# A change to a kernel

A Trainium2 kernel in Tile for eight cores. Each change is traced through the code before it is run; then its result is given, and at the end why.

## The inputs

From the reference program:

~~~python
kernel_name = 'mk_metaformer_d1_conv_nchw256_r4_a75ec5'
_drawn_inputs = setup_float32
def setup_float32(seed: int=0):
    np.random.seed(seed)
    _w = jnp.asarray
    def _rec_inputs():
        import jax
        import jax.numpy as jnp
        _gk = jax.random.key(0)
        x = 7.22e-05 + 1 * jax.random.normal(jax.random.fold_in(_gk, 1), (8, 64, 16, 16), jnp.float32)
        return x
    x = _rec_inputs()
    def _L0_conv_setup():
        import jax, jax.numpy as jnp
        import numpy as np
        key = jax.random.key(0)
        ks = jax.random.split(key, 7)
        B, C, H, W = (8, 64, 16, 16)
        Ck, Cv, Co = (32, 32, 64)
        s = lambda fan_in: 1.0 / np.sqrt(fan_in)
        return {'x': jax.random.normal(ks[0], (B, C, H, W), dtype=jnp.float32), 'w_kq': jax.random.normal(ks[1], (Ck, C), dtype=jnp.float32) * s(C), 'b_kq': jax.random.normal(ks[2], (Ck,), dtype=jnp.float32) * s(C), 'w_v': jax.random.normal(ks[3], (Cv, C), dtype=jnp.float32) * s(C), 'b_v': jax.random.normal(ks[4], (Cv,), dtype=jnp.float32) * s(C), 'w_o': jax.random.normal(ks[5], (Co, Cv), dtype=jnp.float32) * s(Cv), 'b_o': jax.random.normal(ks[6], (Co,), dtype=jnp.float32) * s(Cv)}
    _L0_conv_all = _L0_conv_setup()
    _L0_conv_in = {k: v for k, v in _L0_conv_all.items() if k in ('w_kq', 'b_kq', 'w_v', 'b_v', 'w_o', 'b_o')}
    del _L0_conv_all
    def _L0_ffn_setup():
        import jax, jax.numpy as jnp
        import numpy as np
        N_EXPERTS = 8
        TOP_K = 2
        key = jax.random.key(0)
        ks = jax.random.split(key, 5)
        B, T, C, E, H = (8, 512, 64, 8, 682)
        scale = 1.0 / np.sqrt(C)
        return {'x': jax.random.normal(ks[0], (B, T, C), dtype=jnp.float32), 'router_w': jax.random.normal(ks[1], (E, C), dtype=jnp.float32) * scale, 'w1': jax.random.normal(ks[2], (E, H, C), dtype=jnp.float32) * scale, 'w2': jax.random.normal(ks[3], (E, C, H), dtype=jnp.float32) * (1.0 / np.sqrt(H)), 'w3': jax.random.normal(ks[4], (E, H, C), dtype=jnp.float32) * scale}
    _L0_ffn_all = _L0_ffn_setup()
    _L0_ffn_in = {k: v for k, v in _L0_ffn_all.items() if k in ('router_w', 'w1', 'w2', 'w3')}
    del _L0_ffn_all
    return {'x': x, 'L0_conv_w_kq': _L0_conv_in['w_kq'], 'L0_conv_b_kq': _L0_conv_in['b_kq'], 'L0_conv_w_v': _L0_conv_in['w_v'], 'L0_conv_b_v': _L0_conv_in['b_v'], 'L0_conv_w_o': _L0_conv_in['w_o'], 'L0_conv_b_o': _L0_conv_in['b_o'], 'L0_ffn_router_w': _L0_ffn_in['router_w'], 'L0_ffn_w1': _L0_ffn_in['w1'], 'L0_ffn_w2': _L0_ffn_in['w2'], 'L0_ffn_w3': _L0_ffn_in['w3']}
def setup_float32(seed=0):
    import zlib
    import numpy as np
    out = dict(_drawn_inputs(seed))
    spreads = {}
    factors = {'L0_conv_b_kq': 4.796}
    for name, (base, spread) in spreads.items():
        noise = np.random.default_rng([zlib.crc32(name.encode()), seed]).standard_normal(out[name].shape)
        drawn = base * np.exp(spread * noise) if base else spread * noise
        out[name] = jnp.asarray(drawn.astype(out[name].dtype))
    for name, factor in factors.items():
        out[name] = (out[name] * factor).astype(out[name].dtype)
    return out
def setup_inputs():
    return {k: jnp.asarray(v).astype(jnp.bfloat16) for k, v in setup_float32(0).items()}
~~~

## The kernel

This version passes the check below.

~~~python
import itertools
from concourse import mybir
BANK = 2048
F32 = mybir.dt.float32
BF = mybir.dt.bfloat16
ACT = mybir.ActivationFunctionType
OP = mybir.AluOpType
AX = mybir.AxisListType
ENG = mybir.EngineType
NE = 8
NM = 5
MAIN = 640
REM = 42
BASE0 = 0
CORES = ("core_a", "core_b", "hbm")
def input_shard_spec():
    return {
        "x": (CORES, None, None, None),
        "L0_ffn_w1": (CORES, None, None),
        "L0_ffn_w2": (CORES, None, None),
        "L0_ffn_w3": (CORES, None, None),
    }
def kernel(tc, ins, outs):
    nc = tc.nc
    ins = {k: v[tuple(slice(None) for _ in v.shape)] for k, v in ins.items()}
    out = outs[0][:, :, :, :]
    with tc.sbuf_pool(name="sb", bufs=1) as sb:
        wall = [
            sb.tile([128, NE, 384], BF, name="w13a"),
            sb.tile([128, NE, 448], BF, name="w13b"),
            sb.tile([128, NE, 384], BF, name="w2all"),
        ]
        every = sb.tile([64, NE, 256], BF, name="every")
        with tc.collective(
            replica_groups=[list(range(8))], shared_outs=[w[:] for w in wall] + [every[:]], sems=4
        ) as cc:
            with tc.manual_schedule(engines={ENG.PE, ENG.Activation, ENG.DVE, ENG.SP, ENG.Pool}):
                _body(tc, nc, sb, ins, out, cc, wall, every)
CAP = 128
def _body(tc, nc, sb, ins, out, cc, wall, every):
    x = ins["x"].rearrange("b c h w -> (b c) (h w)")
    w1, w3, w2 = (ins["L0_ffn_" + k].rearrange("e r c -> (e r) c") for k in ("w1", "w3", "w2"))
    def bcast(k, dst, src):
        inc = cc.remote_dma_broadcast_einops(dst, src, remote_sem=cc.sems[k], repeat="R p f -> S p R f")
        cc.wait_inc(cc.sems[k], inc, acquire=[dst])
    def T(shape, dtype, name):
        return sb.tile(shape, dtype, name=name)
    def Z(r, cols, dtype, name):
        t = T([128, cols], dtype, name)
        for a, b in {32: ((32, 64), (64, 128)), 64: ((64, 128),), 0: ((0, 128),)}[r]:
            nc.vector.memset(t[a:b, :], 0.0)
        return t
    ones2 = T([128, 256], BF, "ones2")
    nc.vector.memset(ones2[:], 1.0)
    xs = Z(64, 256, BF, "xs")
    nc.sync.dma_start(out=xs[0:64, :], in_=x)
    wkq = Z(32, 64, BF, "wkq")
    nc.scalar.dma_start(out=wkq[0:32, :], in_=ins["L0_conv_w_kq"])
    bkq = T([32, 1], BF, "bkq")
    bv = T([32, 1], BF, "bv")
    mean64 = T([128, 1], BF, "mean64")
    nc.vector.memset(mean64[:], 1.0 / 64)
    sq, xc = Z(64, 256, BF, "sq"), Z(64, 256, BF, "xc")
    wkqT = Z(64, 32, BF, "wkqT")
    cen = Z(64, 64, BF, "cen")
    w13n = [T([128, NM * 64], BF, f"wn{s}") for s in range(2)]
    w13r = [T([128, 64], BF, f"wr{s}") for s in range(2)]
    for s in range(2):
        nc.vector.memset(w13r[s][:], 0.0)
    woT = Z(0, 64, BF, "woT")
    bvb = Z(0, 128, BF, "bvb")
    nc.vector.memset(bvb[32:33, :], 1.0)
    bkb = Z(0, 128, BF, "bkb")
    wv, wo, rw, n2 = Z(0, 64, BF, "wv"), Z(64, 32, BF, "wo"), Z(0, 64, BF, "rw"), Z(0, 704, BF, "n2")
    for s, w in enumerate((w1, w3)):
        nc.sync.dma_start(out=w13n[s][:], in_=w[0:MAIN].rearrange("(p m) c -> p (m c)", p=128))
    for s, w in enumerate((w1, w3)):
        nc.sync.dma_start(out=w13r[s][0:REM, :], in_=w[MAIN:682])
    nc.sync.dma_start(out=woT[32:33, :], in_=ins["L0_conv_b_o"].unsqueeze(0))
    ident = T([128, 128], BF, "ident")
    nc.gpsimd.affine_select(
        out=ident[:], in_=ones2[:, 0:128], pattern=[[-1, 128]], compare_op=OP.is_equal, fill=0.0, base=0, channel_multiplier=1
    )
    nc.gpsimd.dma_start(out=bkq[:], in_=ins["L0_conv_b_kq"].unsqueeze(1))
    nc.gpsimd.dma_start(out=bv[:], in_=ins["L0_conv_b_v"].unsqueeze(1))
    nc.gpsimd.dma_start(out=wo[0:64, :], in_=ins["L0_conv_w_o"])
    nc.gpsimd.dma_start(out=wv[0:32, :], in_=ins["L0_conv_w_v"])
    nc.gpsimd.dma_start(out=rw[0:8, :], in_=ins["L0_ffn_router_w"])
    nc.gpsimd.dma_start(out=n2[0:64, 0:682], in_=w2)
    tri = T([128, 128], BF, "tri")
    nc.gpsimd.affine_select(
        out=tri[:], in_=ones2[:, 0:128], pattern=[[1, 128]], compare_op=OP.is_ge, fill=0.0, base=0, channel_multiplier=-1
    )
    slot = T([128, 2 * CAP], BF, "slot")
    nc.gpsimd.iota(slot[:], pattern=[[1, 2 * CAP]], base=1, channel_multiplier=0, allow_small_or_imprecise_dtypes=True)
    ident32 = T([128, 128], F32, "ident32")
    nc.gpsimd.tensor_copy(ident32[:], ident[:])
    w2r = T([128, NE, 64], BF, "w2r")
    nc.gpsimd.memset(w2r[:], 0.0)
    nc.gpsimd.memset(wall[1][:, :, 0:64], 0.0)
    nc.scalar.preload_act_table_set("natural_log_exp_and_others")
    eps6 = T([128, 1], F32, "eps6")
    nc.vector.memset(eps6[:], 1e-6)
    eps5 = T([128, 1], F32, "eps5")
    nc.vector.memset(eps5[:], 1e-5)
    t0 = Z(0, 256, BF, "t0")
    wvoT, rw0 = Z(64, 64, BF, "wvoT"), Z(64, 8, BF, "rw0")
    tT, rwT = Z(64, 256, F32, "tT"), Z(64, 8, F32, "rwT")
    nc.vector.tensor_scalar(cen[0:64, :], ident[0:64, 0:64], -1.0 / 64, None, op0=OP.add)
    wloc = [T([128, 384], BF, "l0"), T([128, 384], BF, "l1"), T([128, 384], BF, "l2")]
    class Pass:
        def __init__(self, name, base, tags):
            self.base = base
            self.P = T([128, 2, NE, CAP], BF, name + "P")
            self.PT = T([128, NE, 256], BF, name + "PT")
            self.X = T([128, NE, CAP], BF, name + "X")
            self.hs = T([128, 44, CAP], BF, name + "hs")
            self.hm = T([128, 44, CAP], BF, name + "hm")
            self.ys = T([128, NE, 64], BF, name + "ys")
            self.gs = T([128, NE], F32, name + "gs")
            self.y, self.left, self.tags = {}, {}, tags
    def wcol(e, m):
        return wall[0][:, e, 128 * m : 128 * m + 128] if m < 3 else wall[1][:, e, 128 * m - 192 : 128 * m - 64]
    units = []
    for q in range(4):
        rest = [(e, wall[1][:, e, 64 * (1 - e % 2) : 192 - 64 * (e % 2)], w2r[:, e, :]) for e in (2 * q, 2 * q + 1)]
        full = [
            [(e, wcol(e, m), wall[2][:, e, 64 * m : 64 * m + 64])] for e in (2 * q, 2 * q + 1) for m in range(NM)
        ]
        units += full + [rest] if q < 3 else [rest] + full
    NG = 11
    class Psum:
        def __init__(self, pool, m):
            banks = {"h1": (0, 1), "m": m, "y": (6, 5), "o": (7,)}
            self.pool, self.turn = pool, {k: itertools.cycle(v) for k, v in banks.items()}
        def tile(self, shape, dtype, name, tag):
            return self.pool.tile(shape, dtype, name=name, offset=BANK * next(self.turn[tag]))
    def gather(ps, z, e, n, tag, copy):
        pX = ps.tile([128, n, CAP], F32, "pX", tag)
        for i in range(2):
            nc.tensor.matmul(pX[:], lhsT=tn[:, i], rhs=z.P[:, i, e : e + n, :], start=(i == 0), stop=(i == 1))
        copy(z.X[:, e : e + n, :], pX[:])
    def spread(ps, z, q, tag, copy):
        pT = ps.tile([128, 2, 2, 128], BF, "pT", tag)
        for e in range(2):
            for i in range(2):
                nc.tensor.transpose(pT[:, e, i, :], z.P[:, i, 2 * q + e, :], ident[:])
        copy(z.PT[:, 2 * q : 2 * q + 2, :], pT[:].rearrange("p a b c -> p a (b c)"))
    def hidden(ps, z, k):
        p1 = ps.tile([128, 4, CAP], F32, "p1", "h1")
        p3 = ps.tile([128, 4, CAP], F32, "p3", "m")
        for a in range(4):
            unit = units[4 * k + a]
            for n, (e, w, _) in enumerate(unit):
                fl = dict(start=(n == 0), stop=(n == len(unit) - 1))
                nc.tensor.matmul(p1[:, a, :], lhsT=w[0:64], rhs=z.X[0:64, e, :], **fl)
                nc.tensor.matmul(p3[:, a, :], lhsT=w[64:128], rhs=z.X[64:128, e, :], **fl)
        return p1, p3
    def halves(k):
        n = 2 if k == NG - 1 else 4
        return [(slice(a, a + n), slice(4 * k + a, 4 * k + a + n)) for a in range(0, 4, n)]
    def silu(z, k, p1, p3):
        for a, u in halves(k):
            nc.scalar.activation(z.hs[:, u, :], p1[:, a, :], ACT.Silu)
    def mult(z, k, p1, p3):
        for a, u in halves(k):
            nc.vector.tensor_tensor(z.hm[:, u, :], p3[:, a, :], z.hs[:, u, :], op=OP.mult)
    def gate(z, k, p1, p3):
        silu(z, k, p1, p3)
        mult(z, k, p1, p3)
    gs_of = {0: range(6), 1: range(6, 8)}
    def ymm(ps, z, k):
        for u in range(4 * k, 4 * k + 4):
            for e, _, w2s in units[u]:
                b = e // 2 if e < 6 else e
                if b not in z.y:
                    z.y[b] = ps.tile([128, 136], F32, "p_ye", z.tags[b])
                    z.left[b] = 12 if e < 6 else 6
                p, first = z.y[b], z.left[b] == (12 if e < 6 else 6)
                z.left[b] -= 1
                last = z.left[b] == 0
                if last:
                    for f in gs_of.get(b, ()):
                        for i in range(2):
                            nc.tensor.matmul(
                                p[:, 128 + f : 129 + f], lhsT=z.P[:, i, f, :], rhs=g[:, i, f : f + 1], start=False, stop=False
                            )
                o = 64 * (e % 2)
                nc.tensor.matmul(p[:, o : o + 64], lhsT=z.hm[:, u, :], rhs=w2s, start=first, stop=last)
                if not last:
                    continue
                if b in gs_of:
                    f = slice(gs_of[b][0], gs_of[b][-1] + 1)
                    nc.vector.tensor_copy(z.gs[:, f], p[:, 128 + f.start : 128 + f.stop])
                if e < 6:
                    es = slice(e - 1, e + 1)
                    nc.vector.tensor_tensor(
                        z.ys[:, es, :],
                        p[:, 0:128].rearrange("p (e c) -> p e c", e=2),
                        z.gs[:, es].unsqueeze(2).to_broadcast([128, 2, 64]),
                        op=OP.mult,
                    )
                else:
                    nc.scalar.activation(z.ys[:, e, :], p[:, o : o + 64], ACT.Copy, scale=z.gs[:, e : e + 1])
    with tc.psum_pool(name="ps1", bufs=1) as ps1:
        def pa(bank, shape, dtype=F32):
            return ps1.tile(shape, dtype, name="pa", offset=BANK * bank)
        p_w13 = pa(7, [128, 768], BF)
        def w13_transposes(s, ms):
            for m in ms:
                c = 128 * m + (128 if m > 2 else 0)
                nc.tensor.transpose(
                    p_w13[64 * s : 64 * s + 64, c : c + 128], w13n[s][:, 64 * m : 64 * m + 64], ident[:]
                )
        p_warm = pa(6, [128, 256])
        def warm(n, cols=256):
            for _ in range(n):
                nc.tensor.matmul(p_warm[:, 0:cols], lhsT=ident[:], rhs=ones2[:, 0:cols])
        warm(4)
        p_xc = pa(0, [64, 256])
        nc.tensor.matmul(p_xc[:], lhsT=cen[:], rhs=xs[:])
        p_xc2 = pa(1, [64, 256])
        nc.tensor.matmul(p_xc2[:], lhsT=cen[:], rhs=xs[:])
        nc.scalar.activation(sq[0:64, :], p_xc[:], ACT.Square)
        p_w = pa(2, [64, 32])
        nc.tensor.matmul(p_w[:], lhsT=wkq[:], rhs=ident[:, 0:32])
        warm(1)
        warm(1, 96)
        nc.vector.tensor_copy(xc[0:64, :], p_xc2[:])
        nc.vector.tensor_copy(wkqT[0:64, :], p_w[:])
        p_vT = pa(5, [128, 2])
        for i in range(2):
            nc.tensor.matmul(p_vT[:, i : i + 1], lhsT=sq[:, 128 * i : 128 * i + 128], rhs=mean64[:])
        lrT = T([128, 2], F32, "lrT")
        nc.scalar.activation(lrT[:], p_vT[:], ACT.Ln, bias=eps6[:])
        rT = T([128, 2], F32, "rT")
        nc.scalar.activation(rT[:], lrT[:], ACT.Exp, scale=-0.5)
        warm(1)
        warm(1, 64)
        p_kqT = pa(3, [128, 2, 32])
        for i in range(2):
            nc.tensor.matmul(p_kqT[:, i, :], lhsT=xc[:, 128 * i : 128 * i + 128], rhs=wkqT[:])
        kqT = T([128, 2, 32], BF, "kqT")
        nc.vector.tensor_tensor(kqT[:], p_kqT[:], rT[:].unsqueeze(2).to_broadcast([128, 2, 32]), op=OP.mult)
        nc.vector.tensor_copy(bkb[0:32, :], bkq[:].to_broadcast([32, 128]))
        w13_transposes(0, range(5))
        p_t = pa(4, [32, 256], BF)
        for i in range(2):
            nc.tensor.transpose(p_t[:, 128 * i : 128 * i + 128], kqT[:, i, :], ident[:])
        nc.vector.tensor_copy(t0[0:32, :], p_t[:])
        nc.vector.tensor_copy(bvb[0:32, :], bv[:].to_broadcast([32, 128]))
        w13_transposes(1, range(4))
        nc.scalar.copy(wloc[0][:], p_w13[:, 0:384])
        bcast(0, wall[0][:], wloc[0][:])
        p_s = [pa(i, [128, 256]) for i in range(2)]
        for i in range(2):
            nc.tensor.matmul(p_s[i][:], lhsT=t0[:, 128 * i : 128 * i + 128], rhs=t0[:], start=True, stop=False)
            nc.tensor.matmul(p_s[i][:], lhsT=bkb[:], rhs=t0[:], start=False, stop=True)
        p_sm = pa(5, [64, 128])
        nc.tensor.matmul(p_sm[0:32, 0:64], lhsT=wo[:], rhs=ident[:, 0:64])
        nc.scalar.copy(woT[0:32, :], p_sm[0:32, 0:64])
        p_v = pa(2, [64, 72])
        nc.tensor.matmul(p_v[:, 0:64], lhsT=wv[:], rhs=woT[:])
        nmx = T([128, 2], F32, "nmx")
        nc.vector.tensor_reduce(nmx[:, 0:1], p_s[0][:], axis=AX.X, op=OP.max, negate=True)
        nc.vector.tensor_copy(wvoT[0:64, :], p_v[:, 0:64])
        nc.vector.tensor_reduce(nmx[:, 1:2], p_s[1][:], axis=AX.X, op=OP.max, negate=True)
        zz = T([128, 2], F32, "zz")
        rz = T([128, 2], F32, "rz")
        et = T([128, 2, 256], BF, "et")
        eT = T([128, 2, 256], BF, "eT")
        for i in range(2):
            nc.scalar.activation(
                et[:, i, :], p_s[i][:], ACT.Exp, bias=nmx[:, i : i + 1], accum_out=zz[:, i : i + 1]
            )
        p_x = pa(4, [128, 2, 64])
        for i in range(2):
            nc.tensor.matmul(
                p_x[:, i, :], lhsT=xs[:, 128 * i : 128 * i + 128], rhs=ident[:, 0:64], start=(i == 0), stop=False
            )
        for i in range(2):
            nc.tensor.matmul(p_x[:, i, :], lhsT=bvb[:], rhs=woT[:], start=False, stop=(i == 1))
        w13_transposes(1, range(4, 5))
        for s in range(2):
            o = slice(64 * s, 64 * s + 64)
            nc.tensor.transpose(p_w13[o, 384:512], w13r[s][:], ident[:])
        p_vv = pa(3, [128, 2, 64])
        for i in range(2):
            nc.tensor.matmul(p_vv[:, i, :], lhsT=xc[:, 128 * i : 128 * i + 128], rhs=wvoT[:])
        vT = T([128, 2, 64], BF, "vT")
        nc.vector.tensor_tensor(vT[:], p_vv[:], rT[:].unsqueeze(2).to_broadcast([128, 2, 64]), op=OP.mult)
        nc.tensor.matmul(p_sm[:, 64:72], lhsT=rw[:], rhs=ident[:, 0:8])
        warm(1)
        t32 = T([128, 2, 64], F32, "t32")
        for i in range(2):
            p = pa(i, [128, 2, 128], BF)
            warm(i)
            for j in range(2):
                nc.tensor.transpose(p[:, j, :], et[:, i, 128 * j : 128 * j + 128], ident[:])
            nc.vector.tensor_copy(eT[:, i, :], p[:].rearrange("p a b -> p (a b)"))
            nc.vector.reciprocal(rz[:, i : i + 1], zz[:, i : i + 1])
        xTb = T([128, 2, 64], F32, "xTb")
        nc.scalar.copy(xTb[:], p_x[:])
        nc.scalar.copy(wloc[1][:], p_w13[:, 384:768])
        bcast(1, wall[1][:, :, 64:448], wloc[1][:])
        nc.scalar.copy(rw0[0:64, :], p_sm[:, 64:72])
        p_o = []
        for i in range(2):
            p = pa(3 + i, [128, 64])
            p_o.append(p)
            for j in range(2):
                nc.tensor.matmul(
                    p[:], lhsT=eT[:, i, 128 * j : 128 * j + 128], rhs=vT[:, j, :], start=(j == 0), stop=(j == 1)
                )
        for i in range(2):
            nc.vector.scalar_tensor_tensor(
                t32[:, i, :], p_o[i][:], rz[:, i : i + 1], xTb[:, i, :], op0=OP.mult, op1=OP.add
            )
        nc.tensor.matmul(p_v[:, 64:72], lhsT=cen[:], rhs=rw0[:])
        warm(4)
        nc.scalar.copy(rwT[0:64, :], p_v[:, 64:72])
        for i in range(2):
            p = pa(i, [64, 128])
            nc.tensor.transpose(p[:], t32[:, i, :], ident32[:])
            nc.scalar.copy(tT[0:64, 128 * i : 128 * i + 128], p[:])
        p_w2 = pa(3, [128, 384])
        for m in range(NM):
            nc.tensor.matmul(p_w2[:, 64 * m : 64 * m + 64], lhsT=n2[:, m:MAIN:NM], rhs=ident[:, 0:64])
        for h in range(2):
            nc.tensor.matmul(p_w2[64 * h : 64 * h + 64, 320:384], lhsT=n2[:, MAIN:704], rhs=ident[:, 0:64])
        st = T([128, 2, 6], F32, "st")
        mv = T([128, 2, 2], F32, "mv")
        for i in range(2):
            nc.vector.bn_stats(st[:, i, :], t32[:, i, :])
        for i in range(2):
            nc.vector.bn_aggr(mv[:, i, :], st[:, i, :])
        nm = T([128, 2], F32, "nm")
        nc.vector.tensor_scalar(nm[:], mv[:, :, 0], -1.0, None, op0=OP.mult)
        lr2 = T([128, 2], F32, "lr2")
        nc.scalar.activation(lr2[:], mv[:, :, 1], ACT.Ln, bias=eps5[:])
        rs = T([128, 2], F32, "rs")
        nc.scalar.activation(rs[:], lr2[:], ACT.Exp, scale=-0.5)
        nc.scalar.preload_act_table_set("silu_and_others")
        tn = T([128, 2, 2, 64], BF, "tn")
        for i in range(2):
            nc.gpsimd.tensor_scalar(
                tn[:, i],
                t32[:, i, :].unsqueeze(1).to_broadcast([128, 2, 64]),
                nm[:, i : i + 1],
                rs[:, i : i + 1],
                op0=OP.add,
                op1=OP.mult,
            )
        nc.scalar.copy(wloc[2][:], p_w2[:])
        bcast(2, wall[2][:], wloc[2][:])
        p_l = pa(4, [128, 2, 8])
        for i in range(2):
            nc.tensor.matmul(p_l[:, i, :], lhsT=tT[:, 128 * i : 128 * i + 128], rhs=rwT[:])
        warm(4)
        top = T([128, 2, 8], F32, "top")
        for i in range(2):
            nc.vector.max(top[:, i, :], p_l[:, i, :])
        msk = T([128, 2, 8], BF, "msk")
        nc.vector.tensor_tensor(msk[:], p_l[:], top[:, :, 1:2].to_broadcast([128, 2, 8]), op=OP.is_ge)
        p_c = pa(2, [128, 2, 8])
        nc.tensor.matmul(p_c[:, 0, :], lhsT=tri[:], rhs=msk[:, 0, :])
        nc.tensor.matmul(p_c[:, 1, :], lhsT=tri[:], rhs=msk[:, 1, :], start=True, stop=False)
        nc.tensor.matmul(p_c[:, 1, :], lhsT=ones2[:, 0:128], rhs=msk[:, 0, :], start=False, stop=True)
        p_n = pa(5, [1, 8])
        for i in range(2):
            nc.tensor.matmul(p_n[:], lhsT=ones2[:, 0:1], rhs=msk[:, i, :], start=(i == 0), stop=(i == 1))
        warm(4)
        d = T([128, 2, 8], F32, "d")
        nc.vector.tensor_tensor(d[:], p_l[:], top[:, :, 0:1].to_broadcast([128, 2, 8]), op=OP.subtract)
        nc.vector.tensor_tensor(d[:], d[:], rs[:].unsqueeze(2).to_broadcast([128, 2, 8]), op=OP.mult)
        th = T([128, 2, 8], F32, "th")
        nc.scalar.activation(th[:], d[:], ACT.Tanh, scale=0.5)
        rank = T([128, 2, 8], F32, "rank")
        nc.vector.tensor_tensor(rank[:], p_c[:], msk[:], op=OP.mult)
        one, two = Pass("a", BASE0, {0: "y", 1: "y", 2: "y", 6: "y", 7: "h1"}), Pass("b", CAP - BASE0, {0: "o", 1: "o", 2: "o", 6: "o", 7: "y"})
        def onehot(z, eng, e):
            for i in range(2):
                eng.tensor_scalar(
                    z.P[:, i, e, :], slot[:, z.base : z.base + CAP], rank[:, i, e : e + 1], None, op0=OP.is_equal
                )
        cnt = T([1, 1], mybir.dt.int32, "cnt")
        many = nc.alloc_registers("many", engines=[ENG.PE, ENG.Activation, ENG.DVE])
        load = {r.engine: r for r in many}
        early = Psum(ps1, (2, 3, 4))
        onehot(one, nc.vector, 0)
        nc.vector.tensor_reduce(cnt[:], p_n[:], axis=AX.X, op=OP.max)
        gather(early, one, 0, 1, "y", nc.scalar.copy)
        onehot(one, nc.vector, 1)
        gather(early, one, 1, 1, "y", nc.scalar.copy)
        g0 = hidden(early, one, 0)
        nc.tensor.reg_load(load[ENG.PE], cnt[0:1, 0:1])
        silu(one, 0, *g0)
        num = T([128, 2, 8], F32, "num")
        den = T([128, 2, 8], F32, "den")
        nc.gpsimd.tensor_scalar(den[:], th[:], -1.0, 1.0, op0=OP.mult, op1=OP.add)
        nc.gpsimd.tensor_scalar(num[:], th[:], 1.0, 1.0, op0=OP.mult, op1=OP.add)
        nc.vector.reciprocal(den[:], den[:])
        for e in range(2, 4):
            onehot(one, nc.vector, e)
        ee = T([128, 2, 2, 8], F32, "ee")
        nc.gpsimd.tensor_tensor(ee[:, 1], num[:], den[:], op=OP.mult)
        nc.gpsimd.tensor_tensor(ee[:, 0], ee[:, 1], msk[:], op=OP.mult)
        tr = T([128, 4, 7], F32, "tr")
        e4 = ee[:].rearrange("p a b c -> p (a b) c")
        nc.gpsimd.tensor_tensor(tr[:, :, 0:4], e4[:, :, 0:4], e4[:, :, 4:8], op=OP.add)
        nc.gpsimd.tensor_tensor(tr[:, :, 4:6], tr[:, :, 0:2], tr[:, :, 2:4], op=OP.add)
        nc.gpsimd.tensor_tensor(tr[:, :, 6], tr[:, :, 4], tr[:, :, 5], op=OP.add)
        S = T([128, 2], F32, "S")
        nc.gpsimd.tensor_scalar(S[:], tr[:, 2:4, 6], 1e-9, None, op0=OP.mult)
        nc.gpsimd.tensor_tensor(S[:], S[:], tr[:, 0:2, 6], op=OP.add)
        for h in range(2):
            o = slice(64 * h, 64 * h + 64)
            nc.gpsimd.tensor_copy(w2r[o, h::2, :], wall[2][o, h::2, 320:384])
        g = T([128, 2, 8], BF, "g")
        rS = T([128, 2], F32, "rS")
        for e in range(6, 8):
            onehot(one, nc.gpsimd, e)
        gather(early, one, 2, 2, "o", nc.scalar.copy)
        g1 = hidden(early, one, 1)
        mult(one, 0, *g0)
        onehot(one, nc.vector, 4)
        silu(one, 1, *g1)
        nc.scalar.reg_load(load[ENG.Activation], cnt[0:1, 0:1])
        mult(one, 1, *g1)
        onehot(one, nc.vector, 5)
        nc.vector.reg_load(load[ENG.DVE], cnt[0:1, 0:1])
    yo = T([64, 256], BF, "yo")
    def experts(ps2, overflows):
        def gates():
            nc.vector.reciprocal(rS[:], S[:])
            nc.vector.tensor_tensor(g[:], ee[:, 0], rS[:].unsqueeze(2).to_broadcast([128, 2, 8]), op=OP.mult)
        def overflow():
            gates()
            for e in range(NE):
                onehot(two, nc.vector, e)
            for q in range(4):
                gather(ps2, two, 2 * q, 2, "m", nc.scalar.copy)
                spread(ps2, two, q, "m", nc.scalar.copy)
            for k in range(NG):
                gate(two, k, *hidden(ps2, two, k))
                ymm(ps2, two, k)
            p_f = ps2.tile([64, 256], F32, "p_f", "h1")
            for e in range(NE):
                nc.tensor.matmul(p_f[:], lhsT=two.ys[:, e, :], rhs=two.PT[:, e, :], start=(e == 0), stop=(e == NE - 1))
            nc.vector.tensor_tensor(tT[0:64, :], tT[0:64, :], p_f[:], op=OP.add)
        def main():
            def combine(*es):
                for e in es:
                    nc.tensor.matmul(p_y[:], lhsT=one.ys[:, e, :], rhs=one.PT[:, e, :], start=(e == 0), stop=(e == NE - 1))
            cp = nc.scalar.copy
            def group(k):
                gate(one, k, *hidden(ps2, one, k))
            group(2)
            spread(ps2, one, 0, "y", cp)
            spread(ps2, one, 1, "y", nc.vector.tensor_copy)
            for k in (3, 5, 7):
                group(k)
                if k == 3:
                    gates()
                group(k + 1)
                if k < 7:
                    gather(ps2, one, k + 1, 2, "o", cp)
                else:
                    spread(ps2, one, 2, "o", cp)
                ymm(ps2, one, k - 3)
                ymm(ps2, one, k - 2)
            group(9)
            last = hidden(ps2, one, 10)
            silu(one, 10, *last)
            ymm(ps2, one, 6)
            ymm(ps2, one, 7)
            ymm(ps2, one, 8)
            spread(ps2, one, 3, "m", cp)
            mult(one, 10, *last)
            p_y = ps2.tile([64, 256], F32, "p_y", "o")
            combine(0, 1, 2, 3)
            ymm(ps2, one, 9)
            combine(4, 5)
            ymm(ps2, one, 10)
            combine(6)
            combine(7)
            nc.vector.tensor_tensor(yo[:], p_y[:], tT[0:64, :], op=OP.add)
        for z in (one, two):
            z.y.clear()
        if overflows:
            overflow()
        main()
    many = nc.snap(many, engines=[ENG.PE, ENG.Activation, ENG.DVE], donate=True, min_val=0, max_val=256)
    with tc.If(many > CAP, preferred_fallthrough_block=False) as cmp:
        with tc.psum_pool(name="ps2", bufs=1, reuse_waits="tile") as ps2:
            experts(Psum(ps2, (4, 2, 3)), True)
    with cmp.Else():
        with tc.psum_pool(name="ps3", bufs=1, reuse_waits="tile") as ps3:
            experts(Psum(ps3, (4, 2, 3)), False)
    bcast(3, every[:], yo[:])
    o4 = out.rearrange("r c h w -> c r (h w)")
    nc.sync.dma_start(out=o4, in_=every[:])
~~~

## The check

Each version is built for the chip and then run in the instruction-level simulator with its race detector on. The run must end, and the outputs must be finite and agree with the reference within bounds. A version can fail by a data race, a semaphore race, a deadlock, NaN or inf, wrong values, a read of memory that it has not written, or a refusal by the build. The simulator fills memory that was never written with NaN and refuses most reads of bytes that still belong to an earlier tile. Tile gives a tile its slot at its first write; tiles of one tag take their slots in the order in which the code first writes them, while other ready work may be reordered; a deadlock over slots is found when the kernel is built.

## Change 1, to the kernel above

~~~diff
--- before.py
+++ after.py
@@ -45,37 +45,33 @@
         cc.wait_inc(cc.sems[k], inc, acquire=[dst])
     def T(shape, dtype, name):
         return sb.tile(shape, dtype, name=name)
-    def Z(r, cols, dtype, name):
-        t = T([128, cols], dtype, name)
-        for a, b in {32: ((32, 64), (64, 128)), 64: ((64, 128),), 0: ((0, 128),)}[r]:
-            nc.vector.memset(t[a:b, :], 0.0)
+    def Z(shape, name, rows=((0, 128),)):
+        t = T(shape, BF, name)
+        for a, b in rows:
+            nc.vector.memset(t[a:b], 0.0)
         return t
     ones2 = T([128, 256], BF, "ones2")
     nc.vector.memset(ones2[:], 1.0)
-    xs = Z(64, 256, BF, "xs")
+    xs = Z([128, 256], "xs", ((64, 128),))
     nc.sync.dma_start(out=xs[0:64, :], in_=x)
-    wkq = Z(32, 64, BF, "wkq")
-    nc.scalar.dma_start(out=wkq[0:32, :], in_=ins["L0_conv_w_kq"])
+    wkq = Z([128, 128], "wkq", ((32, 64), (64, 128)))
+    nc.vector.memset(wkq[0:32, 64:128], 0.0)
+    nc.scalar.dma_start(out=wkq[0:32, 0:64], in_=ins["L0_conv_w_kq"])
+    mean64 = T([128, 1], BF, "mean64")
+    nc.vector.memset(mean64[:], 1.0 / 64)
+    cen = Z([128, 128], "cen")
     bkq = T([32, 1], BF, "bkq")
     bv = T([32, 1], BF, "bv")
-    mean64 = T([128, 1], BF, "mean64")
-    nc.vector.memset(mean64[:], 1.0 / 64)
-    sq, xc = Z(64, 256, BF, "sq"), Z(64, 256, BF, "xc")
-    wkqT = Z(64, 32, BF, "wkqT")
-    cen = Z(64, 64, BF, "cen")
-    w13n = [T([128, NM * 64], BF, f"wn{s}") for s in range(2)]
-    w13r = [T([128, 64], BF, f"wr{s}") for s in range(2)]
-    for s in range(2):
-        nc.vector.memset(w13r[s][:], 0.0)
-    woT = Z(0, 64, BF, "woT")
-    bvb = Z(0, 128, BF, "bvb")
+    w13n = T([128, 2, NM, 64], BF, "w13n")
+    w13r = Z([128, 2, 64], "w13r")
+    woT = Z([128, 64], "woT")
+    bvb = Z([128, 128], "bvb")
     nc.vector.memset(bvb[32:33, :], 1.0)
-    bkb = Z(0, 128, BF, "bkb")
-    wv, wo, rw, n2 = Z(0, 64, BF, "wv"), Z(64, 32, BF, "wo"), Z(0, 64, BF, "rw"), Z(0, 704, BF, "n2")
+    wo, wv, rw = Z([128, 128], "wo"), Z([128, 128], "wv"), Z([128, 128], "rw")
     for s, w in enumerate((w1, w3)):
-        nc.sync.dma_start(out=w13n[s][:], in_=w[0:MAIN].rearrange("(p m) c -> p (m c)", p=128))
+        nc.sync.dma_start(out=w13n[:, s], in_=w[0:MAIN].rearrange("(p m) c -> p m c", p=128))
     for s, w in enumerate((w1, w3)):
-        nc.sync.dma_start(out=w13r[s][0:REM, :], in_=w[MAIN:682])
+        nc.sync.dma_start(out=w13r[0:REM, s], in_=w[MAIN:682])
     nc.sync.dma_start(out=woT[32:33, :], in_=ins["L0_conv_b_o"].unsqueeze(0))
     ident = T([128, 128], BF, "ident")
     nc.gpsimd.affine_select(
@@ -83,9 +79,13 @@
     )
     nc.gpsimd.dma_start(out=bkq[:], in_=ins["L0_conv_b_kq"].unsqueeze(1))
     nc.gpsimd.dma_start(out=bv[:], in_=ins["L0_conv_b_v"].unsqueeze(1))
-    nc.gpsimd.dma_start(out=wo[0:64, :], in_=ins["L0_conv_w_o"])
-    nc.gpsimd.dma_start(out=wv[0:32, :], in_=ins["L0_conv_w_v"])
-    nc.gpsimd.dma_start(out=rw[0:8, :], in_=ins["L0_ffn_router_w"])
+    nc.gpsimd.dma_start(out=wo[0:64, 0:32], in_=ins["L0_conv_w_o"])
+    nc.gpsimd.dma_start(out=wv[0:32, 0:64], in_=ins["L0_conv_w_v"])
+    nc.gpsimd.dma_start(out=rw[0:8, 0:64], in_=ins["L0_ffn_router_w"])
+    nc.vector.tensor_scalar(cen[0:64, 0:64], ident[0:64, 0:64], -1.0 / 64, None, op0=OP.add)
+    kqT = Z([128, 2, 128], "kqT")
+    bkb = Z([128, 128], "bkb")
+    n2 = Z([128, 704], "n2")
     nc.gpsimd.dma_start(out=n2[0:64, 0:682], in_=w2)
     tri = T([128, 128], BF, "tri")
     nc.gpsimd.affine_select(
@@ -103,10 +103,6 @@
     nc.vector.memset(eps6[:], 1e-6)
     eps5 = T([128, 1], F32, "eps5")
     nc.vector.memset(eps5[:], 1e-5)
-    t0 = Z(0, 256, BF, "t0")
-    wvoT, rw0 = Z(64, 64, BF, "wvoT"), Z(64, 8, BF, "rw0")
-    tT, rwT = Z(64, 256, F32, "tT"), Z(64, 8, F32, "rwT")
-    nc.vector.tensor_scalar(cen[0:64, :], ident[0:64, 0:64], -1.0 / 64, None, op0=OP.add)
     wloc = [T([128, 384], BF, "l0"), T([128, 384], BF, "l1"), T([128, 384], BF, "l2")]
     class Pass:
         def __init__(self, name, base, tags):
@@ -206,28 +202,28 @@
         def pa(bank, shape, dtype=F32):
             return ps1.tile(shape, dtype, name="pa", offset=BANK * bank)
         p_w13 = pa(7, [128, 768], BF)
-        def w13_transposes(s, ms):
+        def w13_transposes(ms):
             for m in ms:
                 c = 128 * m + (128 if m > 2 else 0)
-                nc.tensor.transpose(
-                    p_w13[64 * s : 64 * s + 64, c : c + 128], w13n[s][:, 64 * m : 64 * m + 64], ident[:]
-                )
+                nc.tensor.transpose(p_w13[:, c : c + 128], w13n[:, :, m, :], ident[:])
         p_warm = pa(6, [128, 256])
         def warm(n, cols=256):
             for _ in range(n):
                 nc.tensor.matmul(p_warm[:, 0:cols], lhsT=ident[:], rhs=ones2[:, 0:cols])
         warm(4)
-        p_xc = pa(0, [64, 256])
+        p_xc = pa(0, [128, 256])
         nc.tensor.matmul(p_xc[:], lhsT=cen[:], rhs=xs[:])
-        p_xc2 = pa(1, [64, 256])
+        p_xc2 = pa(1, [128, 256])
         nc.tensor.matmul(p_xc2[:], lhsT=cen[:], rhs=xs[:])
-        nc.scalar.activation(sq[0:64, :], p_xc[:], ACT.Square)
-        p_w = pa(2, [64, 32])
+        sq = T([128, 256], BF, "sq")
+        nc.scalar.activation(sq[:], p_xc[:], ACT.Square)
+        p_w = pa(2, [128, 32])
         nc.tensor.matmul(p_w[:], lhsT=wkq[:], rhs=ident[:, 0:32])
+        xc = T([128, 256], BF, "xc")
+        nc.vector.tensor_copy(xc[:], p_xc2[:])
+        wkqT = T([128, 32], BF, "wkqT")
+        nc.vector.tensor_copy(wkqT[:], p_w[:])
         warm(1)
-        warm(1, 96)
-        nc.vector.tensor_copy(xc[0:64, :], p_xc2[:])
-        nc.vector.tensor_copy(wkqT[0:64, :], p_w[:])
         p_vT = pa(5, [128, 2])
         for i in range(2):
             nc.tensor.matmul(p_vT[:, i : i + 1], lhsT=sq[:, 128 * i : 128 * i + 128], rhs=mean64[:])
@@ -236,35 +232,38 @@
         rT = T([128, 2], F32, "rT")
         nc.scalar.activation(rT[:], lrT[:], ACT.Exp, scale=-0.5)
         warm(1)
-        warm(1, 64)
         p_kqT = pa(3, [128, 2, 32])
         for i in range(2):
             nc.tensor.matmul(p_kqT[:, i, :], lhsT=xc[:, 128 * i : 128 * i + 128], rhs=wkqT[:])
-        kqT = T([128, 2, 32], BF, "kqT")
-        nc.vector.tensor_tensor(kqT[:], p_kqT[:], rT[:].unsqueeze(2).to_broadcast([128, 2, 32]), op=OP.mult)
+        nc.vector.tensor_tensor(
+            kqT[:, :, 0:32], p_kqT[:], rT[:].unsqueeze(2).to_broadcast([128, 2, 32]), op=OP.mult
+        )
         nc.vector.tensor_copy(bkb[0:32, :], bkq[:].to_broadcast([32, 128]))
-        w13_transposes(0, range(5))
-        p_t = pa(4, [32, 256], BF)
+        w13_transposes(range(4))
+        p_t = pa(4, [128, 256], BF)
         for i in range(2):
             nc.tensor.transpose(p_t[:, 128 * i : 128 * i + 128], kqT[:, i, :], ident[:])
-        nc.vector.tensor_copy(t0[0:32, :], p_t[:])
+        t0 = T([128, 256], BF, "t0")
+        nc.vector.tensor_copy(t0[:], p_t[:])
         nc.vector.tensor_copy(bvb[0:32, :], bv[:].to_broadcast([32, 128]))
-        w13_transposes(1, range(4))
+        w13_transposes(range(4, NM))
+        nc.tensor.transpose(p_w13[:, 384:512], w13r[:].rearrange("p s c -> p (s c)"), ident[:])
         nc.scalar.copy(wloc[0][:], p_w13[:, 0:384])
         bcast(0, wall[0][:], wloc[0][:])
         p_s = [pa(i, [128, 256]) for i in range(2)]
         for i in range(2):
             nc.tensor.matmul(p_s[i][:], lhsT=t0[:, 128 * i : 128 * i + 128], rhs=t0[:], start=True, stop=False)
             nc.tensor.matmul(p_s[i][:], lhsT=bkb[:], rhs=t0[:], start=False, stop=True)
-        p_sm = pa(5, [64, 128])
-        nc.tensor.matmul(p_sm[0:32, 0:64], lhsT=wo[:], rhs=ident[:, 0:64])
+        p_sm = pa(5, [128, 72])
+        nc.tensor.matmul(p_sm[:, 0:64], lhsT=wo[:], rhs=ident[:, 0:64])
         nc.scalar.copy(woT[0:32, :], p_sm[0:32, 0:64])
-        p_v = pa(2, [64, 72])
+        p_v = pa(2, [128, 72])
         nc.tensor.matmul(p_v[:, 0:64], lhsT=wv[:], rhs=woT[:])
         nmx = T([128, 2], F32, "nmx")
-        nc.vector.tensor_reduce(nmx[:, 0:1], p_s[0][:], axis=AX.X, op=OP.max, negate=True)
-        nc.vector.tensor_copy(wvoT[0:64, :], p_v[:, 0:64])
-        nc.vector.tensor_reduce(nmx[:, 1:2], p_s[1][:], axis=AX.X, op=OP.max, negate=True)
+        for i in range(2):
+            nc.vector.tensor_reduce(nmx[:, i : i + 1], p_s[i][:], axis=AX.X, op=OP.max, negate=True)
+        wvoT = T([128, 64], BF, "wvoT")
+        nc.vector.tensor_copy(wvoT[:], p_v[:, 0:64])
         zz = T([128, 2], F32, "zz")
         rz = T([128, 2], F32, "rz")
         et = T([128, 2, 256], BF, "et")
@@ -280,10 +279,6 @@
             )
         for i in range(2):
             nc.tensor.matmul(p_x[:, i, :], lhsT=bvb[:], rhs=woT[:], start=False, stop=(i == 1))
-        w13_transposes(1, range(4, 5))
-        for s in range(2):
-            o = slice(64 * s, 64 * s + 64)
-            nc.tensor.transpose(p_w13[o, 384:512], w13r[s][:], ident[:])
         p_vv = pa(3, [128, 2, 64])
         for i in range(2):
             nc.tensor.matmul(p_vv[:, i, :], lhsT=xc[:, 128 * i : 128 * i + 128], rhs=wvoT[:])
@@ -303,7 +298,8 @@
         nc.scalar.copy(xTb[:], p_x[:])
         nc.scalar.copy(wloc[1][:], p_w13[:, 384:768])
         bcast(1, wall[1][:, :, 64:448], wloc[1][:])
-        nc.scalar.copy(rw0[0:64, :], p_sm[:, 64:72])
+        rw0 = T([128, 8], BF, "rw0")
+        nc.scalar.copy(rw0[:], p_sm[:, 64:72])
         p_o = []
         for i in range(2):
             p = pa(3 + i, [128, 64])
@@ -318,16 +314,19 @@
             )
         nc.tensor.matmul(p_v[:, 64:72], lhsT=cen[:], rhs=rw0[:])
         warm(4)
-        nc.scalar.copy(rwT[0:64, :], p_v[:, 64:72])
-        for i in range(2):
-            p = pa(i, [64, 128])
-            nc.tensor.transpose(p[:], t32[:, i, :], ident32[:])
-            nc.scalar.copy(tT[0:64, 128 * i : 128 * i + 128], p[:])
+        rwT = T([128, 8], F32, "rwT")
+        nc.scalar.copy(rwT[:], p_v[:, 64:72])
+        tT = T([128, 256], F32, "tT")
+        for i in range(2):
+            p = pa(i, [128, 128])
+            nc.tensor.transpose(p[:], t32[:, i, :].unsqueeze(1).to_broadcast([128, 2, 64]), ident32[:])
+            nc.scalar.copy(tT[:, 128 * i : 128 * i + 128], p[:])
         p_w2 = pa(3, [128, 384])
         for m in range(NM):
             nc.tensor.matmul(p_w2[:, 64 * m : 64 * m + 64], lhsT=n2[:, m:MAIN:NM], rhs=ident[:, 0:64])
-        for h in range(2):
-            nc.tensor.matmul(p_w2[64 * h : 64 * h + 64, 320:384], lhsT=n2[:, MAIN:704], rhs=ident[:, 0:64])
+        nc.tensor.matmul(
+            p_w2[:, 320:384], lhsT=n2[:, MAIN:704].unsqueeze(1).to_broadcast([128, 2, 64]), rhs=ident[:, 0:64]
+        )
         st = T([128, 2, 6], F32, "st")
         mv = T([128, 2, 2], F32, "mv")
         for i in range(2):
~~~

### Trace

1. The diff, hunk by hunk.
- `Z` takes a shape and row ranges, bf16 only. `wkq`, `cen`, `wo`, `wv`, `rw` become 128 columns wide; `w13n` and `w13r` become single tiles `[128, 2, NM, 64]` and `[128, 2, 64]`; the early zeroed `sq`, `xc`, `wkqT` go.
- The DMAs into `wo`, `wv`, `rw` get column ranges; the `cen` `tensor_scalar` moves up; `kqT` (`[128, 2, 128]`), `bkb`, `n2` are zeroed after it.
- The zeroed `t0`, `wvoT`, `rw0`, `tT`, `rwT` go.
- `w13_transposes` takes both halves at once into `p_w13` (bank 7); `p_xc`, `p_xc2`, `p_w` (banks 0, 1, 2) get 128 rows; `sq`, `xc`, `wkqT` are made at their copies.
- Two short `warm` calls go; `kqT` is written in columns 0:32; `p_t` (bank 4) gets 128 rows; the rest of `p_w13` is transposed before `wloc[0]`; `p_sm` (bank 5) and `p_v` (bank 2) get 128 rows; both `nmx` reductions precede `wvoT`.
- Late `p_w13` transposes go.
- `rw0` is made at its copy.
- `rwT` and `tT` are made at their copies; the fp32 transposes and the last `p_w2` matmul read stride-0 doubled operands.

2. Do rows 64 to 127 of `sq` and `xc` hold written, harmless data? `cen = Z([128, 128], "cen")` zeroes all of it, then `cen[0:64, 0:64]` is filled. `matmul(p_xc[:], lhsT=cen[:], rhs=xs[:])` now has M=128, so all 128 output rows are written. Column 64 of `cen` is zero, so row 64 is a sum of zeros; `xs` rows 64:128 are memset and rows 0:64 come by DMA. `Square` and the copy move all 128 rows. With `mean64` of 1/64 in all rows, the extra rows add 0 to the variance. Closed by the full memset of `cen`.

3. Is every byte of `wkq` written? Rows 32:64 and 64:128 are memset over 128 columns, rows 0:32 over columns 64:128, and the DMA fills `[0:32, 0:64]`. These regions cover `[128, 128]` without overlap. `p_w` row m is column m of `wkq` for 32 identity columns; rows 64:128 are zero. `wkqT` `[128, 32]` is therefore complete.

4. The scores. `kqT` is zeroed whole, and the DVE product overwrites columns 0:32 of both i. For i=0 the transpose reads `[128, 128]` and writes `p_t[:, 0:128]`; i=1 writes 128:256, 512 bytes a partition in bank 4. Rows 32:127 of `t0` are zero, as the old `Z(0, ...)` made them. `bkb` keeps a full memset before its rows 0:32. Output and input of the transpose are both bf16, as PSUM requires for a transpose. The scores keep their values.

5. The w1/w3 transposes. `w13n[:, :, m, :]` is `[128, 2, 64]` with steps 320 and 1; output row 64*s+c is channel c of weight s, exactly the old halves. m=0 goes to columns 0:128, m=2 to 256:384, m=3 to 512:640, m=4 to 640:768; `w13r` goes to 384:512. All 768 bf16 columns, 1536 bytes, are written before either `wloc` copy. Each pair of output columns is contiguous with even length, the case in which the Trainium skill's PSUM page says each transposed element lands at its own address. `w13r` rows 42:127 come from its memset; the DMA writes only 0:42 of each s.

6. Can the PE array take a 3-D operand in these transposes? The partition is dim 0 and steps one row; the later dims are element steps inside the partition, the form the Trainium skill's SBUF page allows for engine operands. The passing `gather` already gives `lhsT=tn[:, i]`, also `[128, 2, 64]`, though its two dims merge and these do not. Transpose's own shape check is not printed, so a refusal cannot be derived; the element count, 128, agrees with each output. This remains a residual risk.

7. `p_sm` and `p_v`. `wo` is zeroed whole, then `[0:64, 0:32]` loaded, so `p_sm[0:32, 0:64]` is the transpose of `w_o`, copied to `woT[0:32]`. Row 32 of `woT` holds the bias, but `wv` row 32 is zero, so it does not enter `p_v`. `wv` columns 64:127 are zero, so `wvoT` rows 64:127 are zero and `p_vv` is unchanged. `rw` columns 64:127 are zero, so `rw0` rows 64:127 are zero. The later `start` matmuls into columns 64:72 clear bits, not data, and the earlier columns accumulate no more.

8. Do the logits change, now that `tT` rows 64:127 hold a copy of the residual instead of zeros? `rwT` comes from `p_v[:, 64:72]`, which is `cen` transposed times `rw0`. Output rows 64:127 use zero columns of `cen`, so those rows are 0.0. In `p_l` the product of the finite copies with 0.0 adds nothing. `overflow` and `yo` read only `tT[0:64]`. Values hold.

9. The fp32 transposes: `t32[:, i, :].unsqueeze(1).to_broadcast([128, 2, 64])` gives steps 0 and 1, 128 elements; out `[128, 128]` fp32 is 512 bytes in banks 0 and 1. Both copies on ScalarE together fill `tT` columns 0:256 on all rows, so the removed memset is not missed. The old tiles of banks 0 and 1 (the `et` transposes) were read into `eT` earlier, a dependency Tile tracks.

10. `p_w2[:, 320:384]`: the doubled `n2[:, 640:704]` gives rows c and 64+c the same remainder channel, as the two half matmuls did. `n2` is zeroed whole before its DMA, so columns 682:704 and rows 64:127 read zero. The old halves at partition 64 become one full-column output, within bank 3's 1536 used bytes.

11. Could the moved `cen` line make a cycle? DVE waits there for `ident`, made by Pool's `affine_select`, which needs only `ones2`, the first DVE memset. The Pool DMAs between wait for `bkq`/`bv` (no writer) and the memsets of `wo`, `wv`, `rw`, all earlier on DVE. Pool's `n2` DMA waits for the DVE memset after `cen`, while `ident` precedes that DMA on Pool. The chain runs one way.

12. Other order. PE now waits for the `w13r` loads before `wloc[0]`; those SP DMAs need only DVE memsets already issued. `nmx` 1 before `wvoT` needs `p_s[1]`, issued on PE before `p_v`. The removed `warm` calls wrote only `p_warm`, which nothing reads. The four broadcasts and their semaphores are untouched. SBUF growth is under 2 KiB a partition.

13. Weighed: no fault is established. The riskiest new access is the non-mergeable or stride-0 input of `transpose`; the printed shapes agree and its operand form is legal. The riskiest value change, duplicated `tT` rows, is closed by the zero columns of `cen`. The forecast is a pass, with a build refusal as the main alternative.

Verdict before the run: it passes the check (chance of passing: 82 in 100).

### Result

The version was refused by the build.

~~~text
AssertionError: matmul: the stationary operand (lhsT) lowers to [[640, 128], [320, 2], [1, 64]], which must be a [K, M] pattern with exactly one free dimension (got 3 dims including the partition dim); slice or rearrange lhsT so its free dims merge (the compiler back end: "RHS AP can only have one free dimension")
~~~

## Trying a fix

The build allows `lhsT` only one free dimension, and the message applies that to the data operand of `nc.tensor.transpose`. Its numbers are those of `w13n[:, :, m, :]`: a row is 2*5*64 = 640 elements, s steps 320, c steps 1. As 64*1 is not 320, the two free dims cannot merge, unlike `tn[:, i]` in `gather`. The change's `[128, 2, NM, 64]` layout set this off. The same slip stands in the `t32` transpose and the last `p_w2` matmul: `to_broadcast([128, 2, 64])` gives steps 0 and 1. A repair that keeps the full-height outputs must supply 128 columns at one step. Putting m before s does so for `w13n`; a zero-padded 128-column `t32` and a second copy of the remainder in `n2` do so for the others.

~~~diff
--- before.py
+++ after.py
@@ -63,5 +63,5 @@
     bkq = T([32, 1], BF, "bkq")
     bv = T([32, 1], BF, "bv")
-    w13n = T([128, 2, NM, 64], BF, "w13n")
+    w13n = T([128, NM, 2, 64], BF, "w13n")
     w13r = Z([128, 2, 64], "w13r")
     woT = Z([128, 64], "woT")
@@ -70,5 +70,5 @@
     wo, wv, rw = Z([128, 128], "wo"), Z([128, 128], "wv"), Z([128, 128], "rw")
     for s, w in enumerate((w1, w3)):
-        nc.sync.dma_start(out=w13n[:, s], in_=w[0:MAIN].rearrange("(p m) c -> p m c", p=128))
+        nc.sync.dma_start(out=w13n[:, :, s, :], in_=w[0:MAIN].rearrange("(p m) c -> p m c", p=128))
     for s, w in enumerate((w1, w3)):
         nc.sync.dma_start(out=w13r[0:REM, s], in_=w[MAIN:682])
@@ -86,6 +86,7 @@
     kqT = Z([128, 2, 128], "kqT")
     bkb = Z([128, 128], "bkb")
-    n2 = Z([128, 704], "n2")
+    n2 = Z([128, 768], "n2")
     nc.gpsimd.dma_start(out=n2[0:64, 0:682], in_=w2)
+    nc.gpsimd.dma_start(out=n2[0:64, 704:746], in_=w2[:, MAIN:682])
     tri = T([128, 128], BF, "tri")
     nc.gpsimd.affine_select(
@@ -206,5 +207,5 @@
             for m in ms:
                 c = 128 * m + (128 if m > 2 else 0)
-                nc.tensor.transpose(p_w13[:, c : c + 128], w13n[:, :, m, :], ident[:])
+                nc.tensor.transpose(p_w13[:, c : c + 128], w13n[:, m].rearrange("p s c -> p (s c)"), ident[:])
         p_warm = pa(6, [128, 256])
         def warm(n, cols=256):
@@ -287,5 +288,7 @@
         nc.tensor.matmul(p_sm[:, 64:72], lhsT=rw[:], rhs=ident[:, 0:8])
         warm(1)
-        t32 = T([128, 2, 64], F32, "t32")
+        t32w = T([128, 2, 128], F32, "t32w")
+        nc.vector.memset(t32w[:, :, 64:128], 0.0)
+        t32 = t32w[:, :, 0:64]
         for i in range(2):
             p = pa(i, [128, 2, 128], BF)
@@ -320,12 +323,10 @@
         for i in range(2):
             p = pa(i, [128, 128])
-            nc.tensor.transpose(p[:], t32[:, i, :].unsqueeze(1).to_broadcast([128, 2, 64]), ident32[:])
+            nc.tensor.transpose(p[:], t32w[:, i, :], ident32[:])
             nc.scalar.copy(tT[:, 128 * i : 128 * i + 128], p[:])
         p_w2 = pa(3, [128, 384])
         for m in range(NM):
             nc.tensor.matmul(p_w2[:, 64 * m : 64 * m + 64], lhsT=n2[:, m:MAIN:NM], rhs=ident[:, 0:64])
-        nc.tensor.matmul(
-            p_w2[:, 320:384], lhsT=n2[:, MAIN:704].unsqueeze(1).to_broadcast([128, 2, 64]), rhs=ident[:, 0:64]
-        )
+        nc.tensor.matmul(p_w2[:, 320:384], lhsT=n2[:, MAIN:768], rhs=ident[:, 0:64])
         st = T([128, 2, 6], F32, "st")
         mv = T([128, 2, 2], F32, "mv")
~~~

All three stationary operands now have 128 columns at step 1. Row 64*s+c of `p_w13` keeps its weight and channel, `tT` gets zero rows 64:127 as before the change, and both halves of `p_w2[:, 320:384]` hold the remainder. Growth is 640 bytes a partition. New risks are the interleaved DMA destination in `w13n`, the extra Pool DMA and slicing the view `t32`; each has the form of accesses that already build. A pass is likely, unless the refusal hid another fault. Chance of passing: 86 in 100.

The patched version passed the check.

The pass confirms that single-run stationary operands clear the refusal. The patch cures the fault for the check; it was not run on a chip. No engine ordering is relaxed or checker bypassed. The stride-0 doubling of `t32` and `n2` is given up for a padding memset and a second remainder DMA, while the full-height outputs stay. No run tested those two hunks alone, so that these operands would also be refused is likely, not proven. The code shows no further place.

## Why change 1 failed

The deciding rule comes from the refusal, which quotes the compiler back end: the stationary operand may have one free dimension after merging, and the data operand of a transpose is that operand. Before the change each half was its own transpose of `w13n[s][:, 64 * m : 64 * m + 64]`, one run of step 1, and `t32` and the remainder of `n2` were likewise read as single runs.

On a chip. The build refuses this version, so no program exists and nothing reaches a chip.

The trace in hindsight. Step 6 went wrong. It quoted `lhsT=tn[:, i]` and noted that its two dims merge "and these do not", yet rested on "The partition is dim 0 and steps one row; the later dims are element steps". That page rule concerns how partitions are addressed, so it could not show that a stationary operand with two unmerged free dims is legal; step 6 kept a refusal as a residual risk.

The printed code offered a warning: every lhsT of the passing kernel, strided `n2[:, m:MAIN:NM]` included, reduces to one free dim.

Steps 9 and 10 checked only shape and values of the step-0 operands, whose free dims do not merge either; the patched version has neither. Step 13 repeated that "its operand form is legal", which is false for the refused operand. It did rank a build refusal as the main alternative. The value checks of steps 5, 9 and 10 do not bear on the refusal.

To carry over. When a change gives the stationary operand of a matmul or transpose an extra free dim, compute its [step, count] list. Check that the free dims merge into one. A gap between the runs or an outer step of 0 prevents that; a single free dim with a constant positive step, as in `n2[:, m:MAIN:NM]`, is accepted.
